# A change to a kernel

A Trainium2 kernel in raw Bass. Each change is traced through the code before it is run; then its result is given, and at the end why.

## The inputs

The reference program's inputs, by name, type and shape:

~~~text
L0_attn_base: bfloat16 [8, 512, 256]
L0_attn_Wq: bfloat16 [256, 256]
L0_attn_bq: bfloat16 [256]
L0_attn_Wk: bfloat16 [256, 256]
L0_attn_bk: bfloat16 [256]
L0_attn_Wv: bfloat16 [256, 256]
L0_attn_bv: bfloat16 [256]
L0_attn_Wo: bfloat16 [256, 256]
L0_attn_bo: bfloat16 [256]
L0_ffn_gate_w: float32 [8, 256]
L0_ffn_gate_b: float32 [8]
L0_ffn_w1: bfloat16 [8, 176, 256]
L0_ffn_w2: bfloat16 [8, 256, 176]
L0_ffn_w3: bfloat16 [8, 176, 256]
L0_ffn_sw1: bfloat16 [176, 256]
L0_ffn_sw2: bfloat16 [256, 176]
L0_ffn_sw3: bfloat16 [176, 256]
L1_attn_W_in: float32 [1280, 256]
L1_attn_W_dt: float32 [512, 128]
L1_attn_b_dt: float32 [512]
L1_attn_conv_w: float32 [512, 1, 4]
L1_attn_conv_b: float32 [512]
L1_attn_A_log: float32 [512, 16]
L1_attn_D_param: float32 [512]
L1_attn_W_out: float32 [256, 512]
L1_ffn_W_fc: float32 [1024, 256]
L1_ffn_W_proj: float32 [256, 1024]
~~~

## The kernel

This version passes the check below. Parts that the changes do not touch are left out, as marked.

~~~python
from contextlib import ExitStack
import concourse.bass as bass
from concourse import mybir
F32 = mybir.dt.float32
BF16 = mybir.dt.bfloat16
ALU = mybir.AluOpType
ACT = mybir.ActivationFunctionType
AX = mybir.AxisListType
P = 128
NBATCH = 8
T = 512
NT = T // P
D = 256
# ... lines 14 to 16 left out
NEXP = 8
INTER = 176
ROUTED = NEXP * INTER
HID = ROUTED + INTER
MCH = (HID + P - 1) // P
RCH = ROUTED // P
LASTM = HID - (MCH - 1) * P
# ... lines 24 to 29 stand in the diff
FF = 1024
FM = FF // P
GROUP = 64
PER = 64
EPER = 2 * PER
LPER = 3 * PER
BPER = 4 * PER
# ... lines 37 to 42 left out
class Seq:
    def __init__(self, n, reg=None, unit=PER):
        self.n, self.reg, self.par, self.unit = n, reg, n % 2, unit
    def count(self, per, c):
        if self.reg is None:
            return self.n * per + c
        return (self.reg if per == self.unit else self.reg * (per // self.unit)) + (self.n * per + c)
    def moved(self, by):
        return Seq(self.n + by, self.reg, self.unit)
def tile_at(s, n):
    return (s, n) if 0 <= n < PER else (s.moved(1), n - PER) if n >= PER else (s.moved(-1), n + PER)
def exists(s):
    return s.reg is not None or 0 <= s.n < NBATCH
def is_seq(s, n):
    return s.reg is None and s.n == n
def wait(eng, sem, value):
    if not (isinstance(value, int) and value <= 0):
        eng.wait_ge(sem, value)
def counted(eng, value):
    return value if isinstance(value, int) else eng.to_reg(value)
def rounds_norm(site, add=None):
# ... lines 64 to 72 left out
def rounds_norm_bf16(site, add=None):
# ... lines 74 to 85 left out
    for at, e, step in steps:
        out[at].append((e, step))
    return out
def early_rounds():
# ... lines 90 to 94 left out
    steps = [(0, "V", "v_bias"), (1, "V", "v_relu")]
# ... lines 96 to 115 left out
def late_rounds():
    steps = []
    for i in range(MCH):
        at, routed = 3 * i, i >= MCH - RCH
# ... lines 120 to 126 left out
    steps = [(0, "P", "dt"), (0, "P", "bm"), (0, "V", "x4_zero"), (1, "A", "dt_out"), (1, "V", "b_hi"), (1, "P", ("c", 0)),
             (2, "V", "b_rest"), (2, "A", ("c_out", 0)), (3, "V", "b_mid"), (3, "P", ("c", 1)), (3, "S", ("c_store", 0)),
             (4, "V", "b_lo"), (4, "A", ("c_out", 1)), (4, "P", ("c", 2)), (5, "P", "b_turn"), (5, "A", ("c_out", 2)),
             (5, "S", ("c_store", 1)), (6, "A", "b_turned"), (6, "S", ("c_store", 2)), (6, "P", "xs"),
             (7, "P", ("c", 3)), (7, "A", ("x4", 0)), (8, "A", ("c_out", 3)),
             (9, "S", ("c_store", 3)), (9, "A", ("x4", 1)), (9, "P", ("conv", 0)),
             (10, "P", ("conv", 1)), (11, "P", ("conv", 2)), (13, "P", ("conv", 3))]
    for i in range(CT):
        steps += [(10 + i + (i == 3), "A", ("x_tanh", i)), (11 + i + (i == 3), "A", ("x_one", i)),
                  (12 + i + (i == 3), "V", ("u", i))]
# ... lines 137 to 145 stand in the diff
    r = [[("V", ("gated_y", CT - 1))]]
    r += [[("P", ("wout", 0))], [("A", ("w_out", 0))], [("P", ("wout", 1))], [("A", ("w_out", 1))]]
    r += rounds_norm("w", "G") + rounds_norm("f")
    r += [[("P", ("f_turn", 0))], [("A", ("f_turned", 0))], [("P", ("f_turn", 1))], [("A", ("f_turned", 1))]]
    steps = []
    for i in range(FM):
        steps += [(2 * i, "P", ("fc", i)), (2 * i + 1, "A", ("relu", i)), (2 * i + 2, "A", ("square", i))]
# ... lines 153 to 177 left out
EARLY, LATE, BACK, QUANT, GATE = early_rounds(), late_rounds(), back_rounds(), quant_rounds(), gate_rounds()
# ... lines 179 to 197 left out
def place_of(rounds, step):
    return next(k for k, rnd in enumerate(rounds) if any(st == step for _, st in rnd))
def places(rounds):
    at = {}
    for r in rounds:
        for e, step in r:
# ... lines 204 to 213 left out
              ("wo", 0): ("pv_out", 1), ("wo", 1): ("wo_out", 0), "y_turn": ("wo_out", 1), "gate": "y_turned",
              "cw_turn": "gate_abs"}
# ... lines 216 to 221 stand in the diff
            return ctx.enter_context(nc.sbuf_tensor(name, shape, dt))
        def sem(name):
            return ctx.enter_context(nc.semaphore(name))
# ... lines 225 to 236 left out
        wout = sb("wout", [P, CT, D])
        fcT = sb("fcT", [P, KD, FF])
        pjT = sb("pjT", [P, FM, D])
        idf = sb("idf", [P, P])
# ... lines 241 to 254 stand in the diff
        x_in = sb("x_in", [P, NT, D], BF16)
        xn = sb("xn", [P, NT, D], BF16)
        xT = sb("xT", [P, KD, T], BF16)
        cwT = sb("cwT", [3 * NEXP, T], BF16)
        x1 = sb("x1", [P, 2, NT, D], BF16)
        x2 = sb("x2", [P, 2, NT, D], BF16)
# ... lines 261 to 267 stand in the diff
        state = sb("state", [P, NS, T])
        prod = sb("prod", [P, NP, T])
        arena_e, arena_l, arena_b = (sb(n, [P, words]) for n, words in (("arena_e", 3584), ("arena_l", 4608), ("arena_b", 6656)))
        def view(arena, at, shape, dt=F32):
            n = 1
            for s in shape:
                n *= s
            words = n if dt == F32 else n // 2
            v = arena[:, at:at + words]
            if dt != F32:
                v = v.bitcast(dt)
            if len(shape) == 1:
                return v
            names = "abcd"[:len(shape)]
            return v.rearrange(f"p ({' '.join(names)}) -> p {' '.join(names)}", **dict(zip(names[1:], shape[1:])))
# ... lines 283 to 295 left out
        gs = view(arena_l, 3328, [2, T])
        dtl = view(arena_l, 0, [T])
        bp = view(arena_l, 512, [NT, 2, 2, 64], BF16)
        br = view(arena_l, 1024, [NT, 64])
        d_q = view(arena_l, 512, [2, T])
        cs = view(arena_l, 1536, [2, T])
# ... lines 302 to 307 stand in the diff
        hf = view(arena_b, 2560, [FM, T])
        tn = view(arena_b, 2560, [NT, D])
        zs = view(arena_b, 4608, [CT, T])
        st_f = view(arena_b, 0, [2048])
# ... lines 312 to 317 stand in the diff
        mask = du[:, 0, 0:NST]
        sites = ["x", "a", "y", "m", "h", "w", "f", "o"]
# ... lines 320 to 332 left out
        g_ab, g_rl, g_t, g_l, g_q, g_c, g_s, g_sp, g_sc, g_bi, g_rk, cw = (
            sb(f"g{i}", [P, NT, NEXP]) for i in range(12))
# ... lines 335 to 342 stand in the diff
        def xb(i):
            return ps_x[:, i, :].bitcast(BF16)
        early = {e: sem(f"early_{n}_done") for e, n in zip("PAVG", ("pe", "act", "dve", "pool"))}
        late = {e: sem(f"late_{n}_done") for e, n in zip("PAVG", ("pe", "act", "dve", "pool"))}
        back = {e: sem(f"back_{n}_done") for e, n in zip("PAVG", ("pe", "act", "dve", "pool"))}
# ... lines 348 to 353 stand in the diff
        scanned = sem("scanned")
        multiplied = sem("multiplied")
        reduced = sem("reduced")
        y_taken = sem("y_taken")
        c_spread = [sem(f"c_spread{i}") for i in range(8)]
        w_ident = sem("w_ident")
        w_attn = sem("w_attn")
        w_gate = sem("w_gate")
# ... lines 362 to 367 stand in the diff
        ready_a = sem("ready_a")
        ready_out = sem("ready_out")
        ready_in = sem("ready_in")
        ready_taps = sem("ready_taps")
# ... lines 372 to 386 stand in the diff
        def e_done(e, step, ins):
            last_inc(EARLY_AT, e, step, ins, early, EPER)
# ... lines 389 to 408 left out
        def norm_apply(site, dst, src, scale):
            for t in range(NT):
                ins = nc.scalar.activation(dst(t), src(t), ACT.Identity, bias=sh[site][:, t:t + 1],
                                           scale=scale[:, t:t + 1])
# ... lines 413 to 429 left out
        def early_pe(eng, s, step):
# ... lines 431 to 433 left out
            if name == "x_turn":
                wait(eng, early["A"], s.count(EPER, 0))
# ... lines 436 to 439 left out
            elif name == "qk":
                if i == 0 and is_seq(s, 0):
                    eng.wait_ge(w_attn, 16 * ATTN_N)
# ... lines 443 to 489 left out
        def late_pe(eng, s, step):
            name, i = parts_of(step)
            if name == "up1" or name == "up3":
                c = (i + RCH) % MCH
                m = LASTM if c == MCH - 1 else P
                if i == 0 and name == "up1":
                    eng.wait_ge(early["A"], ea(s, "A", "y_turned"))
                    wait(eng, late["A"], s.count(LPER, 0))
                    wait(eng, late["V"], s.count(LPER, 0))
                    if is_seq(s, 0):
                        eng.wait_ge(w_moe, 16 * MOE_N)
                if i > 0:
                    eng.wait_ge(late["V"], la(s, "V", ("silu" if name == "up1" else "gated", i - 1)))
                w, bank = (w1, 0) if name == "up1" else (w3, 1)
# ... lines 504 to 523 left out
            elif name == "dt":
                if is_seq(s, 0):
                    eng.wait_ge(ready_in, 1)
# ... lines 527 to 566 left out
            elif name == "d":
                if i == 0 and is_seq(s, 0):
                    eng.wait_ge(w_ssm, 16 * SSM_N)
                if i < 3:
                    eng.wait_ge(late["V"], la(s, "V", ("u", i + 1)))
                else:
                    eng.wait_ge(late["A"], la(s, "A", ("d_abs", 0)))
                ins = nc.tensor.matmul(ps_x[:, D_BANK[i], :], wdt[:, i * P:(i + 1) * P], dtl, start=True, stop=True)
            l_done("P", step, ins)
        def back_pe(eng, s, step):
            name, i = parts_of(step)
            if name == "z":
                if i > 0:
                    eng.wait_ge(back["V"], bk(s, "V", ("z_silu", i - 1)))
                else:
                    wait(eng, back["A"], s.count(BPER, 0))
                    wait(eng, back["V"], s.count(BPER, 0))
# ... lines 584 to 586 left out
            elif name == "wout":
                if i == 0:
                    if is_seq(s, 0):
                        eng.wait_ge(ready_out, 1)
                    eng.wait_ge(back["V"], bk(s, "V", ("gated_y", CT - 1)))
# ... lines 592 to 618 left out
        def scan_pe(eng, at, j, part):
            s, n = tile_at(at, j + 1)
            if part == 1 and exists(s):
# ... lines 622 to 639 stand in the diff
            if name == "x_turned":
                eng.wait_ge(early["P"], ea(s, "P", "x_turn"))
                ins = nc.scalar.copy(xeT, xb(XE).rearrange("p (k t) -> p k t", k=KD))
            elif name == "qk_out":
                eng.wait_ge(early["P"], ea(s, "P", ("qk", i)))
                ins = nc.scalar.copy((qT, kT)[i % 2][:, i // 2, :], ps_x[:, XE, :])
# ... lines 646 to 666 left out
            elif name == "y_turned":
                eng.wait_ge(early["P"], ea(s, "P", "y_turn"))
                wait(eng, late["P"], s.count(LPER, LATE_AT["P"][("up3", MCH - 1)] - LPER))
# ... lines 670 to 681 left out
            elif name == "cw_turned":
                eng.wait_ge(early["P"], ea(s, "P", "cw_turn"))
                wait(eng, late["P"], s.count(LPER, LATE_AT["P"][("weigh", MCH - 1)] - LPER))
                ins = nc.scalar.copy(cwT[:], xb(XE)[0:3 * NEXP, 0:T])
            e_done("A", step, ins)
        def late_act(eng, s, step):
            name, i = parts_of(step)
            act = nc.scalar.activation
            if i == "apply":
                eng.wait_ge(late["V"], la(s, "V", (name, "shift")))
                ins = norm_apply(name, lambda t: xn[:, t, :],
                                 (lambda t: half_bank(t // 2, t)) if name == "m" else lambda t: x2[:, s.par, t, :], rs[name])
            elif name == "tanh":
# ... lines 695 to 700 stand in the diff
                ins = act(gs[0:m, i % 2, :], ps_x[0:m, 0, :], ACT.Tanh, scale=0.5)
            elif name == "h_turned":
                eng.wait_ge(late["P"], la(s, "P", "h_turn"))
                wait(eng, back["P"], s.count(BPER, BACK_AT["P"][("z", CT - 1)] - 2 * BPER))
                ins = nc.scalar.copy(hT[:, s.par], xb(2).rearrange("p (k t) -> p k t", k=KD))
# ... lines 706 to 708 left out
            elif name == "b_turned":
                eng.wait_ge(late["P"], la(s, "P", "b_turn"))
                wait(eng, b_spread, s.count(PER, -PER))
                ins = nc.scalar.copy(b_rows[:, s.par], xb(0).rearrange("p (k t) -> p k t", k=2))
            elif name == "c_out":
                eng.wait_ge(late["P"], la(s, "P", ("c", i)))
                wait(eng, c_stored[i % 2], s.count(PER, 32 * (i // 2)))
# ... lines 716 to 723 left out
            elif name == "x_tanh":
                eng.wait_ge(late["P"], la(s, "P", ("conv", i)))
                if i == 0:
                    wait(eng, back["P"], s.count(BPER, BACK_AT["P"][("wout", 1)] - 2 * BPER))
                    if is_seq(s, 0):
                        eng.wait_ge(w_ssm, 16 * SSM_N)
                        eng.wait_ge(ready_in, 1)
                ins = act(u[:, s.par, i, :], ps_x[:, CONV_BANK[i], :], ACT.Tanh, bias=cbh[:, i:i + 1], scale=0.5)
            elif name == "x_one":
                eng.wait_ge(late["A"], la(s, "A", ("x_tanh", i)))
# ... lines 734 to 753 stand in the diff
            if i == "apply":
                eng.wait_ge(back["V"], bk(s, "V", (name, "shift")))
                if name == "f":
                    eng.wait_ge(back["G"], bk(s, "G", ("w", "add")))
# ... lines 758 to 762 left out
            elif name == "w_out":
                eng.wait_ge(back["P"], bk(s, "P", ("wout", i)))
                if i == 0:
                    wait(eng, back["G"], s.count(BPER, 0))
# ... lines 767 to 776 left out
            elif name == "p_out":
                eng.wait_ge(back["P"], bk(s, "P", ("gram", i)))
                ins = nc.scalar.copy(po[:, i, :], ps_x[:, XB, 0:D + P])
            b_done("A", step, ins)
# ... lines 781 to 794 stand in the diff
            src = {"x": x_in, "a": yo, "y": x1[:, s.par]}
            def own(prev):
                eng.wait_ge(early["V"], ea(s, "V", prev))
            if i == "stats":
                if name == "x":
                    eng.wait_ge(x_loaded, s.count(PER, PER))
# ... lines 801 to 814 left out
            elif i == "center":
                if name == "x":
                    wait(eng, early["P"], s.count(EPER, 0))
                for t in range(NT):
                    ins = ts(xe[:, t, :], src[name][:, t, :], mb[name][:, t:t + 1], None, ALU.subtract)
            elif i == "inverse":
                eng.wait_ge(early["G"], ea(s, "G", (name, "root")))
# ... lines 822 to 875 left out
            elif name == "gate_bias":
                eng.wait_ge(early["G"], ea(s, "G", "gate_root"))
# ... lines 878 to 910 left out
        def late_dve(eng, s, step):
            name, i = parts_of(step)
            ts, tt, stt = nc.vector.tensor_scalar, nc.vector.tensor_tensor, nc.vector.scalar_tensor_tensor
            src = {"m": lambda t: half_bank(t // 2, t), "h": lambda t: x2[:, s.par, t, :]}
            def own(prev):
                eng.wait_ge(late["V"], la(s, "V", prev))
# ... lines 917 to 932 left out
            elif i == "shift":
                eng.wait_ge(late["G"], la(s, "G", (name, "rstd")))
                ins = norm_shift(name, rs[name])
            elif i == "add":
                eng.wait_ge(late["A"], la(s, "A", ("m", "apply")))
                wait(eng, back["G"], s.count(BPER, BACK_AT["G"][("w", "add")] - 2 * BPER))
                ins = tt(x2[:, s.par], x1[:, s.par], xn[:], ALU.add)
            elif name in ("silu", "weighted", "gated"):
# ... lines 941 to 947 left out
                elif name == "weighted":
                    own(("silu", i))
                    eng.wait_ge(late["P"], la(s, "P", ("weigh", i)))
                    ins = tt(g, g, ps_x[:, 2, :], ALU.mult)
                else:
                    own(("silu" if shared else "weighted", i))
                    eng.wait_ge(late["P"], la(s, "P", ("up3", i)))
# ... lines 955 to 960 stand in the diff
                        ins = tt(hm[:, c, :], g, ps_x[:, 1, :], ALU.mult)
            elif name == "x4_zero":
                own(("m", "stats"))
# ... lines 964 to 975 left out
            elif name == "b_lo":
                own("b_mid")
                for t in range(NT):
                    ins = tt(b_part(2)[:, t], br[:, t, :].rearrange("p (a b n) -> p a b n", a=2, b=2),
                             b_part(1)[:, t], ALU.subtract)
            elif name == "u":
                eng.wait_ge(late["A"], la(s, "A", ("x_one", i)))
                ins = stt(u[:, s.par, i, :], ps_x[:, CONV_BANK[i], :], cb[:, i:i + 1], u[:, s.par, i, :],
# ... lines 984 to 997 stand in the diff
        def b_part(part):
            return bp[:, :, :, :, part * NST:(part + 1) * NST]
        def back_dve(eng, s, step):
            name, i = parts_of(step)
            ts, tt, stt = nc.vector.tensor_scalar, nc.vector.tensor_tensor, nc.vector.scalar_tensor_tensor
            src = {"w": lambda t: tn[:, t, :], "f": lambda t: x3[:, t, :], "o": lambda t: po[:, t, 0:D]}
            def own(prev):
                eng.wait_ge(back["V"], bk(s, "V", prev))
            if i == "stats":
                if name == "f":
                    eng.wait_ge(back["G"], bk(s, "G", ("w", "add")))
# ... lines 1009 to 1025 left out
            elif i == "shift":
                if name == "o":
                    own("o_scale")
                eng.wait_ge(back["G"], bk(s, "G", (name, "rstd")))
# ... lines 1030 to 1033 left out
            elif name == "gated_y":
                own(("z_silu", i))
                eng.wait_ge(y_taken, s.count(PER, NST * (i + 1)))
# ... lines 1037 to 1047 left out
            elif name == "o_r2":
                eng.wait_ge(back["G"], bk(s, "G", "rms"))
# ... lines 1050 to 1053 left out
            elif name == "o_scale":
                eng.wait_ge(back["G"], bk(s, "G", ("o", "rstd")))
# ... lines 1056 to 1061 left out
        def scan_dve(eng, at, j, part):
            s, n = tile_at(at, j - 1)
            if part == 0 and exists(s):
                eng.wait_ge(decayed, s.count(PER, n + 1))
                eng.wait_ge(driven, s.count(PER, n + 1))
                wait(eng, multiplied, s.count(PER, n + 1 - NS if n >= NS or s.par == 1 else n - 1))
                nc.vector.tensor_tensor_scan(state_of(s, n), decay[:, n % NDA, :], ps_b[:, n % NDB, :], 0.0,
# ... lines 1069 to 1079 stand in the diff
                ct = n // NST
                eng.wait_ge(reduced, s.count(PER, n + 1))
                nc.vector.scalar_tensor_tensor(u[:, s.par, ct, :], u[:, s.par, ct, :], dpar[:, ct:ct + 1], ps_y[:],
                                               ALU.mult, ALU.add).then_inc(y_taken, NST)
        def scan_pool(eng, at, j, part):
            s, n = tile_at(at, j - 2)
            if part == 0 and exists(s):
                eng.wait_ge(c_spread[n % 8], s.count(2 * PER, 16 * (n // 8 + 1)))
                wait(eng, reduced, s.count(PER, n + 1 - NP))
                eng.wait_ge(scanned, s.count(PER, n + 1))
                nc.gpsimd.tensor_tensor(prod[:, n % NP, :], state_of(s, n), c_all[:, c_slot(s, n), :],
                                        ALU.mult).then_inc(multiplied, 1)
        def early_pool(eng, s, step):
# ... lines 1093 to 1100 left out
            e_done("G", step, ins)
        def late_pool(eng, s, step):
            name, i = parts_of(step)
            tt = nc.gpsimd.tensor_tensor
            if i == "rstd":
                eng.wait_ge(late["V"], la(s, "V", (name, "eps")))
# ... lines 1107 to 1117 stand in the diff
            tt = nc.gpsimd.tensor_tensor
            if i == "rstd":
                eng.wait_ge(back["V"], bk(s, "V", (name, "eps")))
                ins = norm_rstd(name)
            elif name == "w":
                eng.wait_ge(back["A"], bk(s, "A", ("w", "apply")))
                wait(eng, out_stored, s.count(PER, 0))
# ... lines 1125 to 1135 left out
        def early_sync(eng, s, step):
            if s.reg is None and s.n == NBATCH - 1:
                return
# ... lines 1139 to 1145 stand in the diff
            eng.dma_start(c_rows[s.par, i], cs[:, i % 2, :]).then_inc(c_stored[i % 2], 32)
        def back_sync(eng, s, step):
            eng.wait_ge(back["G"], bk(s, "G", ("o", "add")))
            eng.dma_start(seq_rows(out, s), x3).then_inc(out_stored, PER)
# ... lines 1150 to 1155 stand in the diff
                    continue
                last = n - NC
                if n < NC and s.par == 0:
                    last = max(k for k in range(PER) if c_slot(s.moved(-1), k) == n) - PER
                stored = counted(eng, s.count(PER, PER)) if n == 0 else None
                used = counted(eng, s.count(PER, last + 1))
                if n == 0:
# ... lines 1163 to 1174 stand in the diff
            def own(prev):
                eng.wait_ge(quant["V"], QUANT_AT["V"][(prev, w)])
            if name == "load":
# ... lines 1178 to 1184 left out
                eng.dma_start(dst, src).then_inc(quant["S"], 16)
                return
            if name == "cast":
                eng.wait_ge(quant["S"], 16 * (w + 1))
                ins = nc.vector.tensor_copy(st_b, st_f)
            elif name == "abs":
                own("cast")
# ... lines 1192 to 1210 stand in the diff
            elif name == "minus":
                own("plus")
                if w == 1:
                    eng.wait_ge(quant["P"], 2)
                ins = tt(groups(st_q), groups(st_b), spread32(qnth), ALU.is_lt)
# ... lines 1216 to 1221 left out
            elif name == "turn":
                eng.wait_ge(quant["V"], QUANT_AT["V"][("scale", w // 2)])
# ... lines 1224 to 1260 left out
        def alone(e, eng, fns, chain, extra=None):
# ... lines 1262 to 1271 left out
        def iteration(e, eng, fns, s, first=False):
# ... lines 1273 to 1285 left out
        def program(e, eng, scan_fn, early_fn, late_fn, back_fn, unit=PER, extra=None):
# ... lines 1287 to 1303 left out
        def _(sp):
            sp.dma_start(x_in[:], seq_rows(base, Seq(0))).then_inc(x_loaded, PER)
            kp = lambda a: a.rearrange("(k p) n -> p k n", p=P)
            col = lambda a: a.rearrange("(t p) -> p t", p=P)
            with nc.allow_non_contiguous_dma("small columns"):
                sp.dma_start(idf[:], ident).then_inc(w_ident, 16)
                for dst, src in ((wq[:], kp(wqT)), (wk[:], kp(wkT)), (bqk[:, 0, :], col(bq)), (bqk[:, 1, :], col(b_k)),
                                 (wv[:], kp(wvT)), (bvo[:, 0, :], bv.rearrange("(o d) -> o d", o=1).broadcast_to([P, D])),
# ... lines 1312 to 1330 stand in the diff
        def _(pe):
            def extra(k):
                if k == place_of(EARLY, "wo_bias"):
                    pe.wait_ge(ready_taps, 1)
                    for ct in range(CT):
                        ins = nc.tensor.transpose(ps_x[:, 0, ct * P:(ct + 1) * P],
                                                  taps[:, ct].rearrange("p s h r -> p (s h r)"), idf[:])
                    ins.then_inc(taps_turned, 1)
            program("P", pe, scan_pe, early_pe, late_pe, back_pe, extra=extra)
        @block.scalar
# ... lines 1341 to 1352 stand in the diff
            program("G", pool, scan_pool, early_pool, late_pool, back_pool)
        @block.vector
        def _(dve):
# ... lines 1356 to 1360 left out
            ts, tt, copy = nc.vector.tensor_scalar, nc.vector.tensor_tensor, nc.vector.tensor_copy
# ... lines 1362 to 1364 left out
            begin = place_of(EARLY, ("x", "divide"))
            def prepare(at):
                if at == place_of(EARLY, ("x", "stats")):
                    dve.wait_ge(w_ident, 16)
                    copy(idb[:], idf[:]).then_inc(ready_ident, 1)
                elif at == begin:
# ... lines 1371 to 1377 stand in the diff
                elif at in (begin + 3, begin + 4):
                    k = at - begin - 3
                    link(tt(win_r[:, k, :], win_f[:, k, :], win[:, k, 0, :], ALU.subtract))
                elif at == begin + 5:
                    for k in range(KD):
                        last = copy(win[:, k, 1, :], win_r[:, k, :])
                    link(last)
                elif at in (begin + 6, begin + 7):
                    k = at - begin - 6
                    link(tt(win[:, k, 2, :], win_r[:, k, :], win[:, k, 1, :], ALU.subtract))
# ... lines 1388 to 1400 stand in the diff
                    nc.vector.memset(delta[:, 0, :], 0.0)
                    link(nc.vector.tensor_reduce(mask, idf[:].rearrange("p (b r) -> p r b", r=NST), AX.X, ALU.add))
                    for ct in range(CT):
                        for tap in range(TAPS):
                            last = ts(taps[:, ct, tap, ct % 2, :], mask, cw4[:, ct, tap:tap + 1], None, ALU.mult)
                    last.then_inc(ready_taps, 1)
                elif at == begin + 15:
                    ts(dpar[:], dpar[:], 0.5, None, ALU.mult)
                    flat = wout[:].rearrange("p c d -> p (c d)")
                    ts(flat, flat, 0.5, None, ALU.mult).then_inc(ready_out, 1)
            program("V", dve, scan_dve, early_dve, late_dve, back_dve, extra=prepare)
def kernel(**inputs):
# ... lines 1413 to 1418 left out
    rows = np.arange(3 * NEXP)[:, None] % NEXP
    sel_e = (0.5 * (np.arange(ROUTED)[None, :] // INTER == rows)).astype(bf)
    r = np.arange(P)
    one = ((r % 64 % NST)[:, None] == np.arange(NST)[None, :]) & (r % 64 < 3 * NST)[:, None]
    sel_n = np.repeat((0.5 * one).astype(bf), P, axis=1)
# ... lines 1424 to 1446 left out
~~~

## The check

Each version is built for the chip and then run in the instruction-level simulator with its race detector on. The run must end, and the outputs must be finite and agree with the reference within bounds. A version can fail by a data race, a semaphore race, a deadlock, NaN or inf, wrong values, a read of memory that it has not written, or a refusal by the build. The simulator fills memory that was never written with NaN and refuses most reads of bytes that still belong to an earlier tile.

## Change 1, to the kernel above

~~~diff
--- before.py
+++ after.py
@@ -24,6 +24,9 @@
 DIN = 512
 CT = DIN // P
 NST = 16
+QN = 4
+QC = P // QN
+QG = QC // NST
 NXB = 4
 Y_LAG = 5
 TAPS = 4
@@ -137,9 +140,9 @@
     d0 = (14, 15, 17, 18)
     for i in range(CT):
         k = d0[i]
-        steps += [(k, "P", ("d", i)), (k + 1, "A", ("d_abs", i)), (k + 2, "A", ("d_exp", i)), (k + 3, "A", ("d_log", i)),
-                  (k + 5, "V", ("d_sum", i)), (k + 3, "V", ("d_round", i)), (k + 4, "V", ("d_fix", i)),
-                  (k + 6, "G", ("delta", i)), (k + 7, "G", ("du", i))]
+        steps += [(k, "P", ("d", i)), (k + 1, "A", ("d_abs", i)), (k + 2, "A", ("d_exp", i)), (k + 5, "A", ("d_log", i)),
+                  (k + 6, "V", ("d_sum", i)), (k + 3, "V", ("d_round", i)), (k + 4, "V", ("d_fix", i)),
+                  (k + 7, "G", ("delta", i)), (k + 8, "G", ("du", i)), (k + 10, "S", ("d_store", i))]
     r += placed_at(*steps)
     return r
 def back_rounds():
@@ -216,6 +219,7 @@
 def sandwich(nc, base, wqT, bq, wkT, b_k, wvT, bv, woT, bo, gateT, gate_b, w1T, w3T, w2T, winT, wdtT, b_dt,
              conv_w, conv_b, a_log, d_param, woutT, w_fc, w_proj, ident, tri, sel_e, sel_n, out):
     c_rows = nc.dram_tensor("c_rows", [2, CT, P, T], F32).ap()
+    d_rows = nc.dram_tensor("d_rows", [2, CT, 2, P, T], F32).ap()
     ctx = ExitStack()
     with ctx:
         def sb(name, shape, dt=F32):
@@ -241,14 +245,15 @@
         idb = sb("idb", [P, P], BF16)
         triu = sb("triu", [P, NEXP, NEXP])
         sel_cw = sb("sel_cw", [3 * NEXP, ROUTED], BF16)
-        sel_b = sb("sel_b", [P, NST, 1], BF16)
+        sel_b = sb("sel_b", [P, 1, NST, 1], BF16)
+        sel_s = sb("sel_s", [P, QN, P], BF16)
         b2 = sb("b2", [P, CT])
         cw4 = sb("cw4", [P, CT, TAPS])
         cb = sb("cb", [P, CT])
         cbh = sb("cbh", [P, CT])
         wconv = sb("wconv", [P, DIN])
-        a_neg = sb("a_neg", [P, CT, NST])
-        a_in = sb("a_in", [P, CT, NST])
+        a_neg = sb("a_neg", [P, CT * QN, QN])
+        sel_y = sb("sel_y", [P, QC])
         dpar = sb("dpar", [P, CT])
         half = sb("half", [P, NT * NEXP])
         mhalf = sb("mhalf", [P, NT])
@@ -261,7 +266,8 @@
         hT = sb("hT", [P, 2, KD, T], BF16)
         b_rows = sb("b_rows", [P, 2, 2, T], BF16)
         u = sb("u", [P, 2, CT, T])
-        delta, du = (sb(n, [P, CT + 1, T]) for n in ("delta", "du"))
+        delta, du = (sb(n, [P, QN, T]) for n in ("delta", "du"))
+        d_r = sb("d_r", [P, 2, T])
         NC, NDA, NDB, NS, NP = 5, 4, 2, 3, 4
         c_all = sb("c_all", [P, NC, T])
         decay = sb("decay", [P, NDA, T])
@@ -302,6 +308,10 @@
         x4 = view(arena_l, 2560, [2, T])
         def d_t(i):
             return view(arena_l, 3584 + T * i if i < 2 else 2560 + T * (i - 2), [T])
+        def d_f(i):
+            return d_q[:, i, :] if i < 2 else d_t(i - 2)
+        def d_raw(i):
+            return d_r[:, i, :] if i < 2 else cs[:, i - 2, :]
         x3 = view(arena_b, 0, [NT, D])
         x3T = view(arena_b, 1024, [KD, T])
         po = view(arena_b, 1024, [NT, D + P])
@@ -312,6 +322,8 @@
         st_b = view(arena_b, 2048, [2048], BF16)
         st_a = view(arena_b, 3072, [2048], BF16)
         st_q = view(arena_b, 4096, [2048], BF16)
+        qsum, qthr, qnth = (view(arena_b, 5120 + 32 * i, [32]) for i in range(3))
+        qms, qsc = (view(arena_b, 5216 + 16 * i, [32], BF16) for i in range(2))
         win_f = c_all[:].rearrange("p a t -> p (a t)").rearrange("p (k n) -> p k n", k=KD)
         win_r = u[:].rearrange("p a b t -> p (a b t)")[:, 0:KD * WCOLS].rearrange("p (k n) -> p k n", k=KD)
         taps = delta[:, 0, :].rearrange("p (c s h r) -> p c s h r", c=CT, s=TAPS, h=2)
@@ -335,8 +347,6 @@
         cwr = sb("cwr", [P, NT, NEXP])
         cwp = sb("cwp", [P, NT, 3 * NEXP], BF16)
         rms_s, rms_e, rms_r, r2, o_v, o_s = (sb(f"rm{i}", [P, NT]) for i in range(6))
-        qsum, qthr, qnth = (sb(f"q{i}", [P, 32]) for i in range(3))
-        qms, qsc = (sb(f"qb{i}", [P, 32], BF16) for i in range(2))
         ps_b = ctx.enter_context(nc.psum_tensor("ps_b", [P, 2, T], F32))
         ps_y = ctx.enter_context(nc.psum_tensor("ps_y", [P, T], F32))
         ps_x = ctx.enter_context(nc.psum_tensor("ps_x", [P, 5, T], F32))
@@ -348,6 +358,8 @@
         x_loaded = sem("x_loaded")
         c_stored = [sem(f"c_stored{i}") for i in range(2)]
         out_stored = sem("out_stored")
+        d_stored = [sem(f"d_stored{i}") for i in range(CT)]
+        d_spread = [sem(f"d_spread{i}") for i in range(QN)]
         b_spread = sem("b_spread")
         driven = sem("driven")
         decayed = sem("decayed")
@@ -362,6 +374,7 @@
         w_moe = sem("w_moe")
         w_ssm = sem("w_ssm")
         w_in = sem("w_in")
+        w_a = sem("w_a")
         prep_link = sem("prep_link")
         ready_ident = sem("ready_ident")
         ready_gate = sem("ready_gate")
@@ -372,15 +385,15 @@
         taps_turned = sem("taps_turned")
         ready_conv = sem("ready_conv")
         quant = {e: sem(f"quant_{n}_done") for e, n in zip("PAVS", ("pe", "act", "dve", "dma"))}
-        ATTN_N, GATE_N, MOE_N, SSM_N = 8, 5, 4, 5
+        ATTN_N, GATE_N, MOE_N, SSM_N = 8, 5, 4, 7
         def ea(s, e, step):
             return s.count(EPER, EARLY_AT[e][step])
         def la(s, e, step):
             return s.count(LPER, LATE_AT[e][step])
         def bk(s, e, step):
             return s.count(BPER, BACK_AT[e][step])
-        def slot(s, ct):
-            return ct if ct < CT - 1 else CT - 1 + s.par
+        def parts(n):
+            return n // NST, n % NST // QN, n % QN
         def last_inc(at, e, step, ins, sems, per):
             n = len(at[e])
             ins.then_inc(sems[e], per - n + 1 if at[e][step] == n else 1)
@@ -622,18 +635,20 @@
                 if n == 0:
                     eng.wait_ge(late["A"], la(s, "A", "b_turned"))
                 wait(eng, scanned, s.count(PER, n + 1 - NDB))
-                ct, st = n // NST, n % NST
+                ct, part_n, q = parts(n)
                 lo = 64 * (ct % 2)
-                nc.tensor.matmul(ps_b[:, n % NDB, :], sel_b[lo:lo + 48, st, :].broadcast_to([48, P]),
+                nc.tensor.matmul(ps_b[:, n % NDB, :], sel_s[lo:lo + 48, part_n, :],
                                  b_rows[lo:lo + 48, s.par, ct // 2, :], start=True, stop=True).then_inc(b_spread, 1)
             s, n = tile_at(at, j - 3)
-            if part == 2 and exists(s) and n % NST > 0:
-                for n in [n - 1, n] if n % NST == 1 else [n]:
-                    if n % NST == 0:
-                        wait(eng, y_taken, s.count(PER, n))
-                    eng.wait_ge(multiplied, s.count(PER, n + 1))
-                    nc.tensor.matmul(ps_y[:], idf[:], prod[:, n % NP, :], start=(n % NST == 0),
-                                     stop=(n % NST == NST - 1)).then_inc(reduced, 1)
+            if part == 2 and exists(s) and n % QN == QN - 1:
+                ct, part_n, q = parts(n)
+                if part_n == 0:
+                    wait(eng, y_taken, s.count(PER, NST * ct))
+                eng.wait_ge(multiplied, s.count(PER, n + 1))
+                for q in range(QN):
+                    ins = nc.tensor.matmul(ps_y[q * QC:(q + 1) * QC, :], sel_y[:], prod[:, (n - QN + 1 + q) % NP, :],
+                                           start=(part_n == 0), stop=(part_n == QN - 1))
+                ins.then_inc(reduced, QN)
         def early_act(eng, s, step):
             name, i = parts_of(step)
             act = nc.scalar.activation
@@ -695,6 +710,8 @@
                 eng.wait_ge(late["P"], la(s, "P", ("up1", i)))
                 if i == 0:
                     wait(eng, late["V"], s.count(LPER, 0))
+                    for k in range(CT):
+                        wait(eng, d_stored[k], s.count(PER, 0))
                 if i >= 2:
                     eng.wait_ge(late["V"], la(s, "V", ("gated", i - 2)))
                 m = LASTM if (i + RCH) % MCH == MCH - 1 else P
@@ -734,20 +751,21 @@
                 ins = act(u[:, s.par, i, :], u[:, s.par, i, :], ACT.Identity, bias=1.0)
             elif name == "d_abs":
                 eng.wait_ge(late["P"], la(s, "P", ("d", i)))
-                free_slot(eng, s, i)
+                for k in range(2):
+                    if i == 0:
+                        wait(eng, d_stored[k], s.count(PER, 0))
+                    elif i == 2:
+                        eng.wait_ge(c_stored[k], s.count(PER, PER))
                 bank = D_BANK[i]
                 act(d_t(i), ps_x[:, bank, :], ACT.Abs, bias=b2[:, i:i + 1])
-                ins = act(delta[:, slot(s, i), :], ps_x[:, bank, :], ACT.Relu, bias=b2[:, i:i + 1])
+                ins = act(d_raw(i), ps_x[:, bank, :], ACT.Relu, bias=b2[:, i:i + 1])
             elif name == "d_exp":
                 eng.wait_ge(late["A"], la(s, "A", ("d_abs", i)))
                 ins = act(d_t(i), d_t(i), ACT.Exp, scale=-1.0)
             elif name == "d_log":
-                eng.wait_ge(late["A"], la(s, "A", ("d_exp", i)))
-                ins = act(du[:, slot(s, i), :], d_t(i), ACT.Ln, bias=1.0)
+                eng.wait_ge(late["V"], la(s, "V", ("d_fix", i)))
+                ins = act(d_t(i), d_t(i), ACT.Ln, bias=1.0)
             l_done("A", step, ins)
-        def free_slot(eng, s, ct):
-            back_by = 1 if ct < CT - 1 else 2
-            wait(eng, y_taken, s.count(PER, NST * (ct + 1) - back_by * PER))
         def back_act(eng, s, step):
             name, i = parts_of(step)
             act = nc.scalar.activation
@@ -781,14 +799,14 @@
         def scan_act(eng, at, j, part):
             s, n = tile_at(at, j + 1)
             if part == 0 and exists(s):
-                ct, st = n // NST, n % NST
-                if st == 0:
-                    eng.wait_ge(late["G"], la(s, "G", ("delta", ct)))
+                ct, part_n, q = parts(n)
+                if part_n == 0:
+                    eng.wait_ge(d_spread[q], s.count(4 * PER, 64 * (ct + 1)))
                 if n == 0 and is_seq(s, 0):
-                    eng.wait_ge(ready_in, 1)
+                    eng.wait_ge(ready_a, 2)
                 wait(eng, scanned, s.count(PER, n - NDA + 1))
-                nc.scalar.activation(decay[:, n % NDA, :], delta[:, slot(s, ct), :], ACT.Exp,
-                                     scale=a_neg[:, ct, st:st + 1]).then_inc(decayed, 1)
+                nc.scalar.activation(decay[:, n % NDA, :], delta[:, q, :], ACT.Exp,
+                                     scale=a_neg[:, ct * QN + q, part_n:part_n + 1]).then_inc(decayed, 1)
         def early_dve(eng, s, step):
             name, i = parts_of(step)
             ts, tt, stt = nc.vector.tensor_scalar, nc.vector.tensor_tensor, nc.vector.scalar_tensor_tensor
@@ -955,6 +973,8 @@
                     if i == 0:
                         for k in range(2):
                             wait(eng, c_stored[k], s.count(PER, 0))
+                        for k in range(CT):
+                            wait(eng, d_stored[k], s.count(PER, 0))
                     if shared:
                         ins = stt(hm[0:m, c, :], g, 0.5, ps_x[0:m, 1, :], ALU.mult, ALU.mult)
                     else:
@@ -984,14 +1004,16 @@
                           ALU.add, ALU.mult)
             elif name == "d_round":
                 eng.wait_ge(late["A"], la(s, "A", ("d_exp", i)))
-                ins = ts(d_q[:, i % 2, :], d_t(i), 1.0, -1.0, ALU.add, ALU.add)
+                if i >= 2:
+                    own(("d_sum", i - 2))
+                ins = ts(d_f(i), d_t(i), 1.0, -1.0, ALU.add, ALU.add)
             elif name == "d_fix":
                 own(("d_round", i))
-                ins = tt(d_q[:, i % 2, :], d_t(i), d_q[:, i % 2, :], ALU.subtract)
+                ins = tt(d_f(i), d_t(i), d_f(i), ALU.subtract)
             elif name == "d_sum":
                 own(("d_fix", i))
                 eng.wait_ge(late["A"], la(s, "A", ("d_log", i)))
-                ins = tt(du[:, slot(s, i), :], du[:, slot(s, i), :], d_q[:, i % 2, :], ALU.add)
+                ins = tt(d_f(i), d_t(i), d_f(i), ALU.add)
             l_done("V", step, ins)
         def b_psum():
             return ps_x[:, 1, 0:NT * 64].rearrange("p (t a b n) -> p t a b n", t=NT, a=2, b=2)
@@ -1069,11 +1091,11 @@
                                              ALU.mult, ALU.add).then_inc(scanned, 1)
             s, n = tile_at(at, j)
             if part == 1 and exists(s):
-                ct = n // NST
-                if n % NST == 0:
-                    eng.wait_ge(late["G"], la(s, "G", ("du", ct)))
+                ct, part_n, q = parts(n)
+                if part_n == 0:
+                    eng.wait_ge(d_spread[q], s.count(4 * PER, 64 * (ct + 1)))
                 eng.wait_ge(b_spread, s.count(PER, n + 1))
-                nc.vector.tensor_tensor(ps_b[:, n % NDB, :], du[:, slot(s, ct), :], ps_b[:, n % NDB, :],
+                nc.vector.tensor_tensor(ps_b[:, n % NDB, :], du[:, q, :], ps_b[:, n % NDB, :],
                                         ALU.mult).then_inc(driven, 1)
             s, n = tile_at(at, j - Y_LAG)
             if part == 1 and exists(s) and n % NST == NST - 1:
@@ -1107,11 +1129,11 @@
                 ins = norm_rstd(name)
             elif name == "delta":
                 eng.wait_ge(late["V"], la(s, "V", ("d_sum", i)))
-                ins = tt(delta[:, slot(s, i), :], du[:, slot(s, i), :], delta[:, slot(s, i), :], ALU.add)
+                ins = tt(d_raw(i), d_f(i), d_raw(i), ALU.add)
             elif name == "du":
                 eng.wait_ge(late["G"], la(s, "G", ("delta", i)))
                 eng.wait_ge(late["V"], la(s, "V", ("u", i)))
-                ins = tt(du[:, slot(s, i), :], delta[:, slot(s, i), :], u[:, s.par, i, :], ALU.mult)
+                ins = tt(d_f(i), d_raw(i), u[:, s.par, i, :], ALU.mult)
             l_done("G", step, ins)
         def back_pool(eng, s, step):
             name, i = parts_of(step)
@@ -1139,7 +1161,12 @@
             eng.wait_ge(early["V"], ea(s, "V", "gate_rank"))
             eng.dma_start(x_in[:], seq_rows(base, s.moved(1))).then_inc(x_loaded, PER)
         def late_sync(eng, s, step):
-            i = step[1]
+            name, i = step
+            if name == "d_store":
+                eng.wait_ge(late["G"], la(s, "G", ("du", i)))
+                eng.dma_start(d_rows[s.par, i, 0], d_raw(i)).then_inc(d_stored[i], 32)
+                eng.dma_start(d_rows[s.par, i, 1], d_f(i)).then_inc(d_stored[i], 32)
+                return
             eng.wait_ge(late["A"], la(s, "A", ("c_out", i)))
             if i == 0:
                 wait(eng, multiplied, s.count(PER, -PER))
@@ -1150,6 +1177,22 @@
         def scan_sync(eng, at, j, part):
             if part > 0:
                 return
+            for n in range(-QN, 0) if j == -1 else [j] if j % NST >= NST - QN else []:
+                q = n % QN
+                s, to = tile_at(at, n + QN)
+                if not exists(s):
+                    continue
+                ct = to // NST
+                stored = counted(eng, s.count(PER, PER))
+                used = counted(eng, s.count(PER, to - QN + 1))
+                eng.wait_ge(d_stored[ct], stored)
+                wait(eng, decayed, used)
+                wait(eng, driven, used)
+                for kind, rep in enumerate((delta, du)):
+                    rows = d_rows[s.par, ct, kind].rearrange("(q g o c) t -> q g o c t", q=QN, g=QG, o=1)[q]
+                    for g in range(QG):
+                        eng.dma_start(rep[64 * g:64 * (g + 1), q, :],
+                                      rows[g].broadcast_to([QN, NST, T])).then_inc(d_spread[q], 16)
             for ahead in range(1, NC) if j == -1 else [NC - 1]:
                 s, n = tile_at(at, j + ahead)
                 if not exists(s):
@@ -1163,12 +1206,13 @@
                     for k in range(2):
                         eng.wait_ge(c_stored[k], stored)
                 wait(eng, multiplied, used)
-                rows = c_rows[s.par, n // NST].rearrange("(g n o) t -> n g o t", g=8, o=1)[n % NST]
+                ct, part_n, q = parts(n)
+                rows = c_rows[s.par, ct].rearrange("(q g n o) t -> q n g o t", q=QN, n=QN, o=1)[q, part_n]
                 eng.dma_start(c_all[:, c_slot(s, n), :], rows.broadcast_to([8, NST, T])).then_inc(c_spread[n % 8], 16)
         def groups(v):
             return v.rearrange("p (g n) -> p g n", n=GROUP)
         def spread32(v):
-            return v[:].rearrange("p (g o) -> p g o", o=1).broadcast_to([P, 32, GROUP])
+            return v.rearrange("p (g o) -> p g o", o=1).broadcast_to([P, 32, GROUP])
         def quant_step(e, eng, step):
             name, w = step
             ts, tt = nc.vector.tensor_scalar, nc.vector.tensor_tensor
@@ -1192,19 +1236,19 @@
                 ins = nc.vector.scalar_tensor_tensor(st_a, st_b, -1.0, st_b, ALU.mult, ALU.max)
             elif name == "sum":
                 own("abs")
-                ins = nc.vector.tensor_reduce(qsum[:], groups(st_a), AX.X, ALU.add)
+                ins = nc.vector.tensor_reduce(qsum, groups(st_a), AX.X, ALU.add)
             elif name == "mean":
                 own("sum")
-                ins = ts(qms[:], qsum[:], 1.0 / GROUP, None, ALU.mult)
+                ins = ts(qms, qsum, 1.0 / GROUP, None, ALU.mult)
             elif name == "clip":
                 own("mean")
-                ins = ts(qsc[:], qms[:], 1e-8, None, ALU.max)
+                ins = ts(qsc, qms, 1e-8, None, ALU.max)
             elif name == "above":
                 own("clip")
-                ins = ts(qthr[:], qsc[:], 257.0 / 512.0, None, ALU.mult)
+                ins = ts(qthr, qsc, 257.0 / 512.0, None, ALU.mult)
             elif name == "below":
                 own("above")
-                ins = ts(qnth[:], qsc[:], -257.0 / 512.0, None, ALU.mult)
+                ins = ts(qnth, qsc, -257.0 / 512.0, None, ALU.mult)
             elif name == "plus":
                 own("below")
                 ins = tt(groups(st_a), groups(st_b), spread32(qthr), ALU.is_gt)
@@ -1312,19 +1356,26 @@
                                  (wo[:], kp(woT)), (bvo[:, 1, :], bo.rearrange("(o d) -> o d", o=1).broadcast_to([P, D]))):
                     sp.dma_start(dst, src).then_inc(w_attn, 16)
                 sp.dma_start(win_f, kp(winT)).then_inc(w_in, 16)
-                sp.dma_start(a_in[:], a_log.rearrange("(t p) n -> p t n", p=P)).then_inc(w_in, 16)
                 sp.dma_start(b2[:], col(b_dt)).then_inc(w_in, 16)
                 for dst, src in ((wg_f[:], kp(gateT)), (gb[:], gate_b.rearrange("(o d) -> o d", o=1).broadcast_to([P, NEXP])),
                                  (triu[:].rearrange("p a b -> p (a b)"), tri.broadcast_to([P, NEXP * NEXP])),
-                                 (sel_cw[:], sel_e), (sel_b[:], sel_n.rearrange("p (a b) -> p a b", b=P)[:, :, 0:1])):
+                                 (sel_cw[:], sel_e), (sel_b[:, 0], sel_n.rearrange("p (a b) -> p a b", b=P)[:, :, 0:1])):
                     sp.dma_start(dst, src).then_inc(w_gate, 16)
                 for dst, src in ((wdt[:], wdtT), (cw4[:], conv_w.rearrange("(t p) k -> p t k", p=P)), (cb[:], col(conv_b)),
-                                 (dpar[:], col(d_param)), (wout[:], woutT.rearrange("(t p) d -> p t d", p=P))):
+                                 (dpar[:], col(d_param)), (wout[:], woutT.rearrange("(t p) d -> p t d", p=P)),
+                                 *((sel_y[64 * g:64 * (g + 1), :],
+                                    ident[NST * g:NST * (g + 1), 0:QC].rearrange("(o c) m -> o c m", o=1)
+                                    .broadcast_to([QN, NST, QC])) for g in range(QG))):
                     sp.dma_start(dst, src).then_inc(w_ssm, 16)
                 for dst, src in ((w1[:], kp(w1T)), (w3[:], kp(w3T)),
                                  (w2[:, 0:MCH - 1, :], w2T[0:(MCH - 1) * P, :].rearrange("(m p) d -> p m d", p=P)),
                                  (w2[0:LASTM, MCH - 1, :], w2T[(MCH - 1) * P:, :])):
                     sp.dma_start(dst, src).then_inc(w_moe, 16)
+                for g in range(QG):
+                    for k in range(QN):
+                        at = 64 * g + NST * k
+                        sp.dma_start(a_neg[at:at + NST], a_log.rearrange("(b g c) (s n) -> g s c b n", g=QG, c=NST, s=QN)[g, k]
+                                     ).then_inc(w_a, 16)
             program("S", sp, scan_sync, early_sync, late_sync, back_sync, unit=1)
             sp.wait_ge(out_stored, PER * NBATCH)
         @block.tensor
@@ -1341,12 +1392,15 @@
         def _(act):
             nc.scalar.preload_act_table_set("exp_and_others")
             def extra(k):
-                if k == place_of(EARLY, "x_turned"):
-                    act.wait_ge(w_in, 48)
-                    nc.scalar.activation(a_in[:], a_in[:], ACT.Exp).then_inc(ready_a, 1)
-                elif k == place_of(EARLY, "wo_relu"):
+                if k == place_of(EARLY, "wo_relu"):
                     act.wait_ge(taps_turned, 1)
                     nc.scalar.copy(wconv[:], ps_x[:, 0, :]).then_inc(ready_conv, 1)
+                elif k == place_of(EARLY, ("a", "stats")):
+                    act.wait_ge(w_a, 16 * QG * QN)
+                    nc.scalar.activation(a_neg[:], a_neg[:], ACT.Exp).then_inc(ready_a, 1)
+                elif k == place_of(EARLY, ("a", "aggr")):
+                    act.wait_ge(ready_a, 1)
+                    nc.scalar.activation(a_neg[:], a_neg[:], ACT.Copy, scale=-1.0).then_inc(ready_a, 1)
             program("A", act, scan_act, early_act, late_act, back_act, extra=extra)
         @block.gpsimd
         def _(pool):
@@ -1371,7 +1425,7 @@
                     dve.wait_ge(w_attn, 16 * ATTN_N)
                     link(copy(bqk_f[:], bqk[:]))
                 elif at == begin + 2:
-                    dve.wait_ge(w_in, 48)
+                    dve.wait_ge(w_in, 32)
                     for k in range(KD):
                         last = copy(win[:, k, 0, :], win_f[:, k, :])
                     link(last)
@@ -1388,13 +1442,14 @@
                 elif at == begin + 9:
                     dve.wait_ge(w_gate, 16 * GATE_N)
                     link(copy(wg[:, :, 0, :], wg_f[:]))
+                    for k in range(QN):
+                        copy(sel_s[:, k, :].rearrange("p (g s c) -> p g s c", g=QG, s=QN),
+                             sel_b[:, :, k::QN, :].broadcast_to([P, QG, QN, NST]))
                     link(tt(wg_r[:], wg_f[:], wg[:, :, 0, :], ALU.subtract))
                     link(copy(wg[:, :, 1, :], wg_r[:]))
                     tt(wg[:, :, 2, :], wg_r[:], wg[:, :, 1, :], ALU.subtract).then_inc(ready_gate, 1)
                 elif at == begin + 11:
-                    dve.wait_ge(ready_a, 1)
                     dve.wait_ge(w_ssm, 16 * SSM_N)
-                    ts(a_neg[:], a_in[:], -1.0, None, ALU.mult)
                     ts(cbh[:], cb[:], 0.5, None, ALU.mult)
                     ts(b2[:], b2[:], 2.0, None, ALU.mult).then_inc(ready_in, 1)
                 elif at == begin + 13:
~~~

### Trace

**Step 1. Inventory, in diff order.**
- Constants: `QN=4, QC=32, QG=2`.
- Late rounds: `d_log` moves to k+5, `d_sum` to k+6, `delta` to k+7, `du` to k+8. `("d_store", i)` is added on S at k+10.
- DRAM: `d_rows`.
- SBUF: `sel_s`, `sel_y` and `d_r` are new, `a_neg` is reshaped, `a_in` is gone, `delta` and `du` shrink to 4 slots. `qsum` to `qsc` move into `arena_b`.
- Views `d_f` and `d_raw` reuse `d_q`, `d_t(0..1)`, `d_r` and `cs`.
- Semaphores: `d_stored[4]`, `d_spread[4]`, `w_a`. `SSM_N` becomes 7.
- PE: `sel_s` as stationary; four column-tile matmuls into `ps_y`, `reduced` += 4.
- ACT: waits at tanh and `d_abs`, `d_log`, `scan_act`. DVE: `gated` waits, `d_round/fix/sum`, drive. Pool: `delta`, `du`.
- SP: `d_store`, spreading DMAs, a new `c_rows` index, weight loads.
- Prep: `a_neg` on ACT, `sel_s` on DVE, `w_in` 32.

**Step 2. Is the new layout one consistent map?** Tile n gives `ct = n//16`, `part_n = n%16//4`, `q = n%4`. Partition is 64g+16s+c.
- `a_log "(b g c) (s n)"` with b = 4ct+q: channel 128ct+32q+16g+c, state 4s+part_n.
- `sel_b[:, :, k::QN, :]` takes states k, k+4, k+8, k+12, which is 4s+k.
- `c_rows "(q g n o)"` has an inferred g of 8: row 32q+4·g8+part_n. With g8 = 4g+s this is 32q+16g+4s+part_n, equal to the old row 16·(2q+g)+state.
- `d_rows "(q g o c)"` gives channel 32q+16g+c, repeated 4 times over s.
- `sel_y` at 64g+16s+c is ident row 16g+c, columns 0..31, so it sums over s into 16g+c. Output partition 32q+16g+c is the channel.

All five agree.

**Step 3. PE reduction.** At n%4==3, `prod[:, (n-QN+1+q) % NP]` is slot q, since NP=4. `multiplied >= n+1` covers all four tiles. The outputs start at partitions 0, 32, 64, 96, with M=32 and K=128. The Trainium skill's PSUM page states that `first_mm` clears the bank over only the 32-partition quadrants written. So would four open groups in one bank clear each other? No: each q has its own quadrant, and `start=(part_n == 0)` opens each once per ct. All four use the same full row tile, so the row-tile collision does not arise. The increment of 4 sits on the last matmul, and matmuls complete in order.

**Step 4. Does `reduced` in fours stall Pool for ever?** Pool tile 4 (j=6) needs `reduced >= 1`, now met by PE at j=6 part 2, which needs `multiplied >= 4` from j=5. PE at j=6 part 1 needs scanned 6, so DVE tile 5, which asks for multiplied 3 or 4. No cycle exists within the scan. Slack for n%4==0 fell from two j steps to none. Early, late and back steps lie between, and `iteration` is left out, so their interleaving cannot be traced. For y, tile 15 at j=20 needs reduced 16, which PE gives at j=18; the next opening, n=19 at j=22, needs y_taken 16, given at j=20.

**Step 5. Spreading DMAs.** Each (ct, q) has 2 kinds × 2 g × 16 = 64, matching `64*(ct+1)`; four cts give 256 = `4*PER`. At j=12..15, to=j+4 and `used = to-3`, so tile to-4 = (ct-1, part 3, q) has been decayed and driven. Those readers had themselves waited for the previous 64, so increments of two cts never mix. ACT tile 16 at j=15 wants SP's j=12 work, which wants driven 13 from DVE j=12: forward only. At j=60..63, `to` is 0..3 of the next sequence; the last one skips by `exists`. At j=-1, n=-4..-1 gives q=0..3, and a negative `used` is skipped for sequence 0.

**Step 6. Can `d_stored` mix sequences?** It gains 64 per sequence. ACT tanh i==0 of the next sequence waits all four at `s.count(PER, 0)`, long before the next `d_store`, which depends on later ACT work. Closed. For `d_rows` reuse two sequences on, `du` of s+2 needs `u`, and `x_tanh` waits `("wout", 1)` of s, behind every scan tile of s. That closes the reuse.

**Step 7. Arena lifetimes.** `d_f(2)` is `d_t(0)`. `d_round(2)` carries `own(("d_sum", 0))`, and `d_sum(0)` follows `d_log(0)`. Both fall in round 20, with `d_sum(0)` listed earlier, so DVE does not block itself; round 21 is the same for 1 and 3. `d_log` is in place and waits `d_fix`. `d_raw(2..3)` is `cs`: `d_abs` i==2 waits both `c_stored` at count(PER,PER) = two stores of 32. The next sequence's `gs` lies over `d_f(2..3)` and is held by the tanh waits; `gated` 0 holds `hm` the same way. Later `c_out` and `b_hi` writes follow those on their own queues. Views on lines 283 to 295 are left out.

**Step 8. First use of `delta[:,0]` and `du[:,0]`.** Prep uses them as `taps` and `mask`. The first spread waits `d_stored[0]`, behind `du`, `u`, conv and `ready_conv`, hence `taps_turned`. That orders the overwrite.

**Step 9. Prep counts.** `w_in`: `win_f` and `b2` = 32. `w_ssm`: 5+2 = 7, and PE waits it at `d` 0, covering `sel_y`. `w_a`: 8×16 = `16*QG*QN`. `ready_a` reaches 2 by exp, wait 1, then Copy with scale -1; `scan_act` waits 2. If `wo_relu` and `("a", "stats")` shared a round, the `elif` would skip the exp; yet `yo` feeds the "a" statistics, so they should follow it, though those lines are left out. `sel_s` is copied after `w_gate`, with `ready_gate` on a later DVE instruction.

**Step 10. Quant scratch and space.** The scratch spans words 5120..5248, above `st_q` (4096..5120) and inside 6656. `zs` overlaps it, but also `st_q`, which was already guarded. Space: delta/du -4096, `d_r` +4096, `sel_s` +1024, `sel_y` +128, `a_in` -256, q arrays -512: +384 bytes per partition. The total cannot be formed.

**Step 11. SP queue order.** `d_store` must be issued before SP reaches the matching spread. Stores sit at rounds 24 to 28; ct 0 is wanted at j=60. The late tail grows by three rounds, and how rounds map to j is left out.

**Step 12. Weighing.** No printed line yields a race, a wrong index or an unmet count. The riskiest new access is the spread DMA over a `delta`/`du` slot, closed by `wait(eng, decayed, used)` and `wait(eng, driven, used)`. What remains is a hang from Pool's reduced slack or SP order. The forecast is a pass, with deadlock as the main alternative.

Verdict before the run: it passes the check (chance of passing: 68 in 100).

### Result

The version passed the check. It also gave the right result on a Trainium2 chip.

## Why change 1 passed

A near version failed with a semaphore race:

~~~text
SemaphoreRace: SP (I-116) waits for semaphore $116 d_stored0 >= 32, which can be met by SP (I-102) (incremented it to 16), SP (I-103) (incremented it to 32) and also by SP (I-110) (incremented it to 48), SP (I-111) (incremented it to 64): on hardware the wait may pass after either.
~~~

From that version to this one:

~~~diff
--- before.py
+++ after.py
@@ -359,5 +359,5 @@
         c_stored = [sem(f"c_stored{i}") for i in range(2)]
         out_stored = sem("out_stored")
-        d_stored = [sem(f"d_stored{i}") for i in range(2)]
+        d_stored = [sem(f"d_stored{i}") for i in range(CT)]
         d_spread = [sem(f"d_spread{i}") for i in range(QN)]
         b_spread = sem("b_spread")
@@ -711,4 +711,6 @@
                 if i == 0:
                     wait(eng, late["V"], s.count(LPER, 0))
+                    for k in range(CT):
+                        wait(eng, d_stored[k], s.count(PER, 0))
                 if i >= 2:
                     eng.wait_ge(late["V"], la(s, "V", ("gated", i - 2)))
@@ -751,5 +753,5 @@
                 eng.wait_ge(late["P"], la(s, "P", ("d", i)))
                 for k in range(2):
-                    if i < 2:
+                    if i == 0:
                         wait(eng, d_stored[k], s.count(PER, 0))
                     elif i == 2:
@@ -972,4 +974,5 @@
                         for k in range(2):
                             wait(eng, c_stored[k], s.count(PER, 0))
+                        for k in range(CT):
                             wait(eng, d_stored[k], s.count(PER, 0))
                     if shared:
@@ -1162,6 +1165,6 @@
             if name == "d_store":
                 eng.wait_ge(late["G"], la(s, "G", ("du", i)))
-                eng.dma_start(d_rows[s.par, i, 0], d_raw(i)).then_inc(d_stored[i % 2], 16)
-                eng.dma_start(d_rows[s.par, i, 1], d_f(i)).then_inc(d_stored[i % 2], 16)
+                eng.dma_start(d_rows[s.par, i, 0], d_raw(i)).then_inc(d_stored[i], 32)
+                eng.dma_start(d_rows[s.par, i, 1], d_f(i)).then_inc(d_stored[i], 32)
                 return
             eng.wait_ge(late["A"], la(s, "A", ("c_out", i)))
@@ -1181,7 +1184,8 @@
                     continue
                 ct = to // NST
-                stored = counted(eng, s.count(PER, 32 * (ct // 2 + 1)))
+                stored = counted(eng, s.count(PER, PER))
                 used = counted(eng, s.count(PER, to - QN + 1))
-                eng.wait_ge(d_stored[ct % 2], stored)
+                eng.wait_ge(d_stored[ct], stored)
+                wait(eng, decayed, used)
                 wait(eng, driven, used)
                 for kind, rep in enumerate((delta, du)):
~~~

The weak place is the handover from `d_store` to the spreading DMAs. In the near version, stores of `ct` 0 and 2 added 16 each to `d_stored[i % 2]`, so `d_stored0` got four increments per sequence. The message lists them: SP I-102, I-103, I-110 and I-111 reach 16, 32, 48 and 64, and I-116 waits for 32. I-102 and I-103 are likely the `ct` 0 stores, I-110 and I-111 those of `ct` 2. As a DMA's engines finish independently, engine increments of the second pair could fill a count of 32 while a `ct` 0 store is still landing.

The deciding rule is in the Trainium skill's DMA page: with two DMAs in flight on one semaphore, neither ordered after the other, only a count that includes both proves that the data of either landed. The message applies it to I-116. Here `d_stored` has `CT` entries, each store adds 32, and `eng.wait_ge(d_stored[ct], stored)` asks for `s.count(PER, PER)`, both stores of that `ct`. The next sequence's stores cannot join in: ACT's `tanh` 0 first waits all four semaphores at `s.count(PER, 0)`, and the later `d_store` depends on that work.

The same diff adds `wait(eng, decayed, used)`; the message shows nothing about its absence.

The trace in hindsight. The forecast was right, and step 6 comes nearest to the reason: 64 per sequence, with `tanh` holding back the next one. It asked only about mixing of sequences, though; mixing between `ct` 0 and 2, the near version's fault, was never raised.

Step 4 has two false values. Tile 5 does not need "multiplied 3 or 4": n >= NS, so it needs exactly 3. "Slack for n%4==0 fell from two j steps" holds only for tiles 0, 16, 32 and 48; for the others, such as tile 4 (reduced at j=7, wanted at j=10), it was three.

The pass settles, for the check and the chip run, the doubts over Pool's slack and SP order. Steps 4, 7, 9 and 11 leaned partly on left-out lines.

To carry over. When a change adds DMAs that share a semaphore, check that each wait's value counts every increment on it, except those ordered after the wait or after the increments that it counts.
